# A change to a kernel

A Trainium2 kernel in raw Bass. Each change is traced through the code before it is run; then its result is given, and at the end why.

## The inputs

From the reference program:

~~~python
kernel_name = 'mk_vit_tower_d1_tok_img1024_r4_3bfeac'
~~~

The reference program's inputs, by name, type and shape:

~~~text
x: float32 [16, 4, 128, 256]
L0_tok_w1: float32 [32, 128]
L0_tok_b1: float32 [32]
L0_tok_w2: float32 [512, 32]
L0_tok_b2: float32 [512]
L0_attn_W_qkv: float32 [768, 256]
L0_attn_b_qkv: float32 [768]
L0_attn_W_o: float32 [256, 256]
L0_attn_b_o: float32 [256]
L0_ffn_gate_w: float32 [64, 256]
L0_ffn_gate_bias: float32 [64]
L0_ffn_eg_w: float32 [64, 128, 256]
L0_ffn_eu_w: float32 [64, 128, 256]
L0_ffn_ed_w: float32 [64, 256, 128]
L0_ffn_sg_w: float32 [256, 256]
L0_ffn_su_w: float32 [256, 256]
L0_ffn_sd_w: float32 [256, 256]
~~~

## The kernel

This version passes the check below. Parts that the changes do not touch are left out, as marked.

~~~python
import concourse.bass as bass
from concourse import mybir
from contextlib import ExitStack
F32 = mybir.dt.float32
BF16 = mybir.dt.bfloat16
I32 = mybir.dt.int32
ALU = mybir.AluOpType
ACT = mybir.ActivationFunctionType
AX = mybir.AxisListType.X
SP, PE, POOL = mybir.EngineType.SP, mybir.EngineType.PE, mybir.EngineType.Pool
SCALAR, VECTOR = mybir.EngineType.Activation, mybir.EngineType.DVE
P = 128
NB = 16
NG = 4
D = 256
KT = D // P
TOKENS = NB * P
HID = 32
HEADS, HD = 16, 16
GH = 4
NGRP = HEADS // GH
E, INTER, TOPK = 64, 128, 6
EG, TOPG = 8, 4
EPS = 1e-5
BIG = 3.0e38
NEG = -1.0e30
REGION = TOKENS + P
SLOTS = E * REGION
ROW = D + 2
W_AT, TO_AT = D, D + 1
NTILES = (TOKENS * TOPK - E) // P + E
U = 12
TURNS = -(-NTILES // U)
NT = TURNS * U
NTAB = NT + 2
RING = 8
NY = 4
NFIN = 6
NROW = 4
DEAD = 20
NOWHERE = 1 << 30
WCOLS = KT * 2 * INTER + D
_at = 0
C_AT = {}
# ... lines 45 to 48 left out
C_COLS = _at
def wait(eng, sem, n):
    if not isinstance(n, int) or n > 0:
        eng.wait_ge(sem, n)
def build(nc, x, w1t, b1, w2t, b2, wqkv, bqkv, wo, bo, gate, gbias, sgu, sd, wexp, const, out):
    ds = bass.ds
    slots_dram = nc.dram_tensor("slot_rows", (SLOTS + DEAD * P, ROW), F32, kind="Internal").ap()
    y_dram = nc.dram_tensor("y_rows", (TOKENS * TOPK + NY * P, D), F32, kind="Internal").ap()
    with ExitStack() as ctx:
        def sb(name, shape, dt=F32):
            return ctx.enter_context(nc.sbuf_tensor(name, shape, dt))
        def psum(name):
            return ctx.enter_context(nc.psum_tensor(name, [P, 512], F32))
        def sem(name):
            return ctx.enter_context(nc.semaphore(name))
        const_sb = sb("const_sb", [P, C_COLS])
        def c(name, rows=P):
            at, n = C_AT[name]
            return const_sb[0:rows, at:at + n]
# ... lines 68 to 73 left out
        w1_sb = sb("w1_sb", [P, HID])
        b1_sb = sb("b1_sb", [HID, 1])
# ... lines 76 to 78 left out
        bqkv_sb = sb("bqkv_sb", [P, 6])
        bv_wide = sb("bv_wide", [P, KT, P])
        wo_sb = sb("wo_sb", [P, KT, D])
# ... lines 82 to 88 left out
        xsum = sb("xsum", [P, NB])
        gel = sb("gel", [HID, 5, NB])
        wtok = sb("wtok", [P, NB, NG])
# ... lines 92 to 104 left out
        bq_small = sb("bq_small", [P, 2])
        bk_half = sb("bk_half", [P, 2, 2])
# ... lines 107 to 153 left out
        def row_of(img):
            n = img % NROW
            return row[:, n, :, :] if n < NROW - 2 else early_rows[:, n - NROW + 2, :, :]
# ... lines 157 to 160 left out
        at = NB * D
# ... lines 162 to 169 left out
        psQ, psO, psA, psX, psC = ps[0:4], ps[4], ps[5], ps[6], ps[7]
# ... lines 171 to 173 left out
        def S(name):
            if name not in s:
                s[name] = sem(name)
            return s[name]
        weights_in = {name: S(f"{name}_in") for name in ("w1", "b1", "w2", "b2", "wqkv", "bqkv", "wo", "bo", "gbias",
                                                         "gate", "sgu", "sd")}
# ... lines 180 to 202 left out
        def image_loop(eng, step, first, last):
            for b in range(first, last + 1):
                step(b, b % 2)
        PARTS = ((0, 4), (4, NB))
        ACT_SUMS = {-3: (0, 2), -2: (4, 5), -1: (6, 7, 8), 0: (9, 10, 12, 14)}
        DVE_SUMS = {-3: (1, 3), 0: (11, 13, 15)}
        TABLES = 4
        def has(b, lo=0, hi=NB - 1):
            return not isinstance(b, int) or lo <= b <= hi
# ... lines 212 to 227 left out
                    for v, m in zip(vals, most)]
        @block.sync
        def _(sp):
            for j in range(4):
                sp.dma_start(x_sb[:, j, :, :], x[j].rearrange("g c d -> c g d")).then_inc(x_in[j], 16)
                if j == 0:
                    sp.dma_start(w1_sb[:], w1t).then_inc(weights_in["w1"], 16)
                    sp.dma_start(b1_sb[:], b1).then_inc(weights_in["b1"], 16)
            sp.dma_start(w2_sb[:], w2t).then_inc(weights_in["w2"], 16)
            sp.dma_start(b2_sb[:], b2).then_inc(weights_in["b2"], 16)
            sp.dma_start(const_sb[:], const).then_inc(const_in, 16)
            sp.dma_start(wqkv_sb[:], wqkv).then_inc(weights_in["wqkv"], 16)
            sp.dma_start(bqkv_sb[:], bqkv).then_inc(weights_in["bqkv"], 16)
            sp.dma_start(wo_sb[:], wo).then_inc(weights_in["wo"], 16)
            sp.dma_start(bo_sb[:], bo.to_broadcast([P, D])).then_inc(weights_in["bo"], 16)
            for j in range(1, 4):
                sp.dma_start(x_sb[:, 4 * j:4 * j + 4, :, :].rearrange("p b g d -> p (b g) d"),
# ... lines 245 to 279 left out
        def _(pool):
# ... lines 281 to 285 left out
            def roots(lo, hi, n):
                nc.gpsimd.tensor_scalar(rv[:, lo:hi], mv[:, lo:hi, 1], EPS, None, ALU.add).then_inc(S("var_eps"), 1)
                pool.wait_ge(S("var_eps"), n)
                nc.gpsimd.tensor_tensor(rs[:, lo:hi], rv[:, lo:hi], minus_half[:, lo:hi], ALU.pow).then_inc(
                    S("root_ready"), 1)
            nc.gpsimd.memset(minus_half[:], -0.5).then_inc(S("half_set"), 1)
            pool.wait_ge(S("half_set"), 1)
            pool.wait_ge(S("var_ready"), 2)
            roots(0, 2, 1)
            pool.wait_ge(S("bias_joined"), 1)
            def step(b, par):
                v, e = b + 1, b - 3
                def scatter(choices):
                    for k in choices:
                        nc.gpsimd.indirect_dma_start(
                            out=slots_dram,
                            out_offset=bass.IndirectOffsetOnAxis(ap=slot_ix[:, e % NROW, k:k + 1], axis=0),
                            in_=row_of(e)[:, k, :], in_offset=None).then_inc(scattered[e % NROW], 16)
                if has(v):
                    pool.wait_ge(S("ln1_done"), v + 1)
                    nc.gpsimd.tensor_tensor(h_all[:, v, :], h_all[:, v, :], bo_sb[:], ALU.add).then_inc(
                        S("bias_added"), 1)
                if -2 < b <= NB:
                    pool.wait_ge(S("var_ready"), b + 4 if b < 0 else 2 * b + 4 if b <= 12 else b + 16)
                    roots(0 if has(b + 3) else 1, 2 if has(b - 1) else 1, b + 3)
                if has(e):
                    pool.wait_ge(S("row_ready"), e + 1)
                    pool.sem_inc(S("pool_step"), 1)
                    scatter(range(TOPK))
            image_loop(pool, step, -2, NB + 2)
            pool.wait_ge(S("tab_ready"), TABLES)
            def scatter_tile(i, q, t, tail):
                a = q % NY
# ... lines 319 to 329 left out
        def _(act):
            summed = [0]
            def sum_image(b):
                act.wait_ge(x_in[min(b, 3 + b // 4)], 16)
                if summed[0]:
                    act.wait_ge(S("sum_act"), summed[0])
                summed[0] += 1
                nc.scalar.activation(junk, x_sb[:, b, :, :].rearrange("p g d -> p (g d)"), ACT.Identity,
                                     accum_out=xsum[:, b:b + 1]).then_inc(S("sum_act"), 1)
            def mixing_tanh(part):
                lo, hi = PARTS[part]
                act.wait_ge(S("tok_hid"), 2 * part + 1)
                nc.scalar.activation(gel[:, 3, lo:hi], gel[:, 2, lo:hi], ACT.Tanh, scale=0.7978845608028654).then_inc(
                    S("tok_tanh"), 1)
            def mixing_exp(part):
                lo, hi = PARTS[part]
                act.wait_ge(S("tok_shift"), part + 1)
                nc.scalar.activation(wexpd[:, lo:hi, :], wshift[:, lo:hi, :], ACT.Exp).then_inc(S("tok_exp"), 1)
            for img in ACT_SUMS[-3]:
                sum_image(img)
            mixing_tanh(0)
            mixing_exp(0)
            act.wait_ge(weights_in["bqkv"], 16)
            def shared_tanh(j):
                for m in range(2):
                    act.wait_ge(S("gu_done"), 4 * j + m + 1)
                    wait(act, S("sh_chain"), 2 * (j - 1) + m + 1)
                    nc.scalar.activation(sth[:, m, :], psG[m][:], ACT.Tanh, scale=0.5).then_inc(S("gu_tanh"), 1)
            def step(b, par):
                a, v, cc, d, q = b + 2, b + 1, b - 1, b - 2, 1 - par
                if isinstance(b, int) and b in ACT_SUMS:
                    for img in ACT_SUMS[b][0:3 if b else 2]:
                        sum_image(img)
                if isinstance(b, int) and b == 1:
                    mixing_exp(1)
                def exp(img, g):
                    n, sp = NGRP * img + g, g % 2
                    act.wait_ge(S("nmax_ready"), n + 1)
                    wait(act, S("prob_transposed"), n - 1)
                    for j in range(GH):
                        last = nc.scalar.activation(prob[:, sp, j, :], psQ[g][:, j * P:(j + 1) * P], ACT.Exp,
                                                    bias=nmax[:, g, j:j + 1])
                    last.then_inc(S("exp_done"), 1)
# ... lines 373 to 384 left out
                def queries(m):
                    nc.scalar.activation(qt[:, par, m, :], psA[:, m * P:(m + 1) * P], ACT.Identity,
                                         bias=bq_small[:, m:m + 1], scale=HD ** -0.5).then_inc(S("q_ready"), 1)
# ... lines 388 to 390 left out
                if has(v):
                    act.wait_ge(S("v_done"), v + 1)
                    wait(act, S("pv_done"), NGRP * (v - 1))
                    nc.scalar.copy(vaug[:, q, :, 0:HD], psA[:, 0:D].rearrange("p (h d) -> p h d", d=HD)).then_inc(
                        S("v_ready"), 1)
                if has(b):
                    exp(b, 2)
                    exp(b, 3)
                if isinstance(b, int) and b == 0:
                    for img in ACT_SUMS[0][2:]:
                        sum_image(img)
                if has(d):
                    act.wait_ge(S("x2_transposed"), d + 1)
                    nc.scalar.copy(x2t_all[:, d, :], psX[:, 0:D]).then_inc(S("x2t_ready"), 1)
                if has(cc):
                    act.wait_ge(S("o_transposed"), cc + 1)
                    wait(act, S("proj_done"), cc)
                    nc.scalar.copy(ont[:].rearrange("p a k -> p (a k)"), psC[:, 0:D]).then_inc(S("ont_ready"), 1)
                if has(a):
                    act.wait_ge(S("xn_transposed"), a + 1)
                    wait(act, S("v_done"), a - 1)
                    nc.scalar.copy(xnt[:, par].rearrange("p a k -> p (a k)"), psA[:, 0:D]).then_inc(
                        S("xnt_ready"), 1)
                if has(d):
                    act.wait_ge(S("gate_done"), d + 1)
                    wait(act, S("score_read"), d)
                    nc.scalar.activation(gth[:], psX[:, 0:E], ACT.Tanh, scale=0.5).then_inc(S("gate_tanh"), 1)
                if has(b):
                    turn(2)
# ... lines 420 to 433 left out
                    act.wait_ge(S("pv_done"), NGRP * (b + 1))
                    wait(act, S("ot_turned"), b)
                    nc.scalar.copy(ot_sb[:].rearrange("p a k -> p (a k)"), psO[:]).then_inc(S("ot_ready"), 1)
                if isinstance(b, int) and b == 0:
                    mixing_tanh(1)
                if isinstance(b, int) and b == NB + 1:
                    shared_tanh(0)
            image_loop(act, step, -2, NB + 1)
# ... lines 442 to 471 left out
        def _(dve):
            tok = [0]
            def link(ins, chain, base, count):
                count[0] += 1
                ins.then_inc(S(chain), 1)
                dve.wait_ge(S(chain), base + count[0])
            def start(chain):
                dve.sem_clear(S(chain))
                return [0]
# ... lines 481 to 490 left out
            def sum_image(b):
                dve.wait_ge(x_in[min(b, 3 + b // 4)], 16)
                nc.vector.reduce_sum(xsum[:, b:b + 1], x_sb[:, b, :, :].rearrange("p g d -> p (g d)"),
                                     axis=AX).then_inc(S("sum_dve"), 1)
            def lk(ins):
                link(ins, "tok_chain", 0, tok)
            def hidden(part):
                lo, hi = PARTS[part]
                n, at = hi - lo, psC if part else psA
                dve.wait_ge(weights_in["b1"], 16)
                dve.wait_ge(S("tok_h"), part + 1)
                g = [gel[:, k, lo:hi] for k in range(5)]
                lk(nc.vector.tensor_scalar(g[0], at[0:HID, 0:n], 1.0 / D, b1_sb[:, 0:1], ALU.mult, ALU.add))
                lk(nc.vector.tensor_tensor(g[1], g[0], g[0], ALU.mult))
                lk(nc.vector.tensor_scalar(g[1], g[1], 0.044715, 1.0, ALU.mult, ALU.add))
                nc.vector.tensor_tensor(g[2], g[0], g[1], ALU.mult).then_inc(S("tok_hid"), 1)
                if part == 0:
                    dve.wait_ge(const_in, 16)
                    nc.vector.tensor_copy(ident_b[:], ident)
                    for k in range(GH):
                        nc.vector.tensor_copy(causal_b[:, k, :], c("causal"))
                    nc.vector.tensor_copy(before_b[:], c("before"))
                    nc.vector.tensor_copy(upto_b[:], c("upto", E)).then_inc(S("consts_ready"), 1)
            def gelu(part):
                lo, hi = PARTS[part]
                g = [gel[:, k, lo:hi] for k in range(5)]
                dve.wait_ge(S("tok_tanh"), part + 1)
                nc.vector.scalar_tensor_tensor(out=g[4], in0=g[3], scalar=1.0, in1=g[0],
                                               op0=ALU.add, op1=ALU.mult).then_inc(S("tok_hid"), 1)
            def weights(part):
                lo, hi = PARTS[part]
                n, at = hi - lo, psC if part else psA
                dve.wait_ge(S("tok_w"), part + 1)
                dve.wait_ge(weights_in["b2"], 16)
                lk(nc.vector.scalar_tensor_tensor(
                    out=wtok[:, lo:hi, :], in0=at[:, 0:NG * n].rearrange("p (g b) -> p b g", g=NG), scalar=0.5,
                    in1=b2_sb[:].unsqueeze(1).to_broadcast([P, n, NG]), op0=ALU.mult, op1=ALU.add))
                lk(nc.vector.tensor_reduce(wsm[:, 0, lo:hi], wtok[:, lo:hi, :], axis=AX, op=ALU.max))
                nc.vector.tensor_tensor(wshift[:, lo:hi, :], wtok[:, lo:hi, :],
                                        wsm[:, 0, lo:hi].unsqueeze(2).to_broadcast([P, n, NG]),
                                        ALU.subtract).then_inc(S("tok_shift"), 1)
                dve.wait_ge(S("tok_exp"), part + 1)
                lk(nc.vector.tensor_reduce(wsm[:, 1, lo:hi], wexpd[:, lo:hi, :], axis=AX, op=ALU.add))
                lk(nc.vector.reciprocal(wsm[:, 2, lo:hi], wsm[:, 1, lo:hi]))
                lk(nc.vector.tensor_tensor(wtok[:, lo:hi, :], wexpd[:, lo:hi, :],
                                           wsm[:, 2, lo:hi].unsqueeze(2).to_broadcast([P, n, NG]), ALU.mult))
            for img in DVE_SUMS[-3]:
                sum_image(img)
            hidden(0)
            gelu(0)
            weights(0)
            def image(t, img):
                return t[:, ds(img, 1), :].rearrange("p a d -> p (a d)")
            def mix(a, g):
                hb = image(h_all, a)
                xg = x_sb[:, ds(a, 1), g, :].rearrange("p a d -> p (a d)")
                wg = wtok[:, ds(a, 1), g:g + 1].rearrange("p a d -> p (a d)")
                if g == 0:
                    dve.sem_clear(S("mix_chain"))
                    nc.vector.tensor_scalar(hb, xg, wg, None, ALU.mult).then_inc(S("mix_chain"), 1)
                    return
                dve.wait_ge(S("mix_chain"), g)
                nc.vector.scalar_tensor_tensor(out=hb, in0=xg, scalar=wg, in1=hb, op0=ALU.mult,
                                               op1=ALU.add).then_inc(S("mix_chain"), 1)
            def apply(src, dst, which):
                return nc.vector.tensor_scalar(dst, src, mv[:, which, 0:1], rs[:, which:which + 1],
                                               ALU.subtract, ALU.mult)
# ... lines 558 to 566 left out
            def normalise(cc):
                dve.wait_ge(S("c2_chain"), cc + 1)
                wait(dve, S("o_transposed"), cc)
                nc.vector.tensor_tensor(o_sb[:].rearrange("p (h d) -> p h d", d=HD), o3[:, :, 0:HD],
                                        rden[:].unsqueeze(2).to_broadcast([P, HEADS, HD]), ALU.mult).then_inc(
                    S("o_ready"), 1)
            ROUTE = 12
            def route(d, q, k):
                if k == 0:
                    dve.sem_clear(S("g_chain"))
                    dve.wait_ge(S("gate_tanh"), d + 1)
                    nc.vector.scalar_tensor_tensor(out=score[:], in0=gth[:], scalar=0.5, in1=gbias_half[:],
                                                   op0=ALU.mult, op1=ALU.add).then_inc(S("score_read"), 1)
                    return
                if k == 1:
                    dve.wait_ge(S("score_read"), d + 1)
                else:
                    dve.wait_ge(S("g_chain"), k - 1)
                mk = masked[:, q, :]
                def done(ins):
                    ins.then_inc(S("g_chain"), 1)
                if k == 1:
                    done(nc.vector.tensor_reduce(gmx[:, 0:EG], score[:].rearrange("p (g e) -> p g e", g=EG),
                                                 axis=AX, op=ALU.max))
                elif k == 2:
                    done(nc.vector.max(gmx8[:], gmx[:]))
                elif k == 3:
                    done(nc.vector.match_replace(gmr[:], gmx8[:], gmx[:], -BIG))
                elif k == 4:
                    done(nc.vector.tensor_scalar(gsel[:], gmr[:, 0:EG], -BIG, None, ALU.is_equal))
                elif k == 5:
                    done(nc.vector.tensor_tensor(mk[:, 0:E].rearrange("p (g e) -> p g e", g=EG),
                                                 score[:].rearrange("p (g e) -> p g e", g=EG),
                                                 gsel[:].unsqueeze(2).to_broadcast([P, EG, EG]), ALU.mult))
                elif k == 6:
                    done(nc.vector.max(top8[:], mk))
                elif k == 7:
                    done(nc.vector.match_replace(topr[:], top8[:], mk, -BIG))
                elif k == 8:
                    nc.vector.tensor_scalar(sel_b[:, q, :], topr[:, 0:E], -BIG, None, ALU.is_equal).then_inc(
                        S("sel_ready"), 1)
                    done(nc.vector.reduce_sum(tsum[:], top8[:, 2:8], axis=AX))
                elif k == 9:
                    done(nc.vector.tensor_scalar(tsum[:], tsum[:], 1e-8, None, ALU.add))
                elif k == 10:
                    done(nc.vector.reciprocal(tinv[:, q:q + 1], tsum[:]))
                elif k == 11:
                    at = C_AT["dest"][0]
                    done(nc.vector.tensor_copy(
                        row_of(d)[:, :, TO_AT:TO_AT + 1].rearrange("p k o -> p (k o)").bitcast(I32),
                        const_sb[:, ds(at + TOPK * d, TOPK)].bitcast(I32)))
                elif k == ROUTE:
                    pass
            def place(d, q, k):
                if k == 0:
                    dve.sem_clear(S("d_chain"))
                    dve.wait_ge(S("pos_done"), d + 1)
                    nc.vector.tensor_tensor(key0[:], psC[:, 0:E], c("ebase"), ALU.add).then_inc(S("key_read"), 1)
                    nc.vector.tensor_tensor(selsum[:, 0:E], selsum[:, 0:E], sel_b[:, q, :], ALU.add).then_inc(
                        S("d_chain"), 1)
                elif k == 1:
                    dve.wait_ge(S("key_read"), d + 1)
                    nc.vector.tensor_tensor(key[:], key0[:], sel_b[:, q, :], ALU.mult).then_inc(S("d_chain"), 1)
                elif k == 2:
                    dve.wait_ge(S("d_chain"), 2)
                    nc.vector.max(key8[:], key[:]).then_inc(S("d_chain"), 1)
                elif k == 3:
                    dve.wait_ge(S("d_chain"), 3)
                    nc.vector.tensor_scalar(slot_ix[:, d % NROW, :], key8[:, 0:TOPK], 1.0, None, ALU.subtract)
                elif k == 4:
                    nc.vector.tensor_tensor(wjunk[:], key[:].unsqueeze(1).to_broadcast([P, TOPK, E]),
                                            key8[:, 0:TOPK].unsqueeze(2).to_broadcast([P, TOPK, E]),
                                            ALU.is_equal).then_inc(S("d_chain"), 1)
                elif k == 5:
                    dve.wait_ge(S("d_chain"), 4)
                    nc.vector.tensor_tensor(wjunk[:], wjunk[:], masked[:, q, 0:E].unsqueeze(1).to_broadcast([P, TOPK, E]),
                                            ALU.mult).then_inc(S("d_chain"), 1)
                elif k == 6:
                    dve.wait_ge(S("d_chain"), 5)
                    nc.vector.reduce_sum(wraw[:], wjunk[:], axis=AX).then_inc(S("d_chain"), 1)
                elif k == 7:
                    dve.wait_ge(S("d_chain"), 6)
                    nc.vector.tensor_scalar(row_of(d)[:, :, W_AT:W_AT + 1].rearrange("p k o -> p (k o)"), wraw[:],
                                            tinv[:, q:q + 1], None, ALU.mult).then_inc(S("row_ready"), 1)
            def shared_gate(j):
                for m in range(2):
                    dve.wait_ge(S("gu_tanh"), 2 * j + m + 1)
                    nc.vector.scalar_tensor_tensor(out=sth[:, m, :], in0=sth[:, m, :], scalar=1.0, in1=psG[m][:],
                                                   op0=ALU.add, op1=ALU.mult).then_inc(S("sh_mul"), 1)
            def shared_mul(j):
                for m in range(2):
                    dve.wait_ge(S("gu_done"), 4 * j + 3 + m)
                    dve.wait_ge(S("sh_mul"), 2 * j + m + 1)
                    wait(dve, S("shared_done"), 4 * (j - 1))
                    nc.vector.scalar_tensor_tensor(out=sht[:, j % 2, m, :], in0=sth[:, m, :], scalar=0.5,
                                                   in1=psU[m][:], op0=ALU.mult, op1=ALU.mult).then_inc(
                        S("sh_chain"), 1)
            def shared_out(j):
                for n in range(4):
                    hb = h_all[:, 4 * j + n, :]
                    dve.wait_ge(S("shared_done"), 4 * j + n + 1)
                    nc.vector.tensor_tensor(hb, hb, psD[n % 2][:, 0:D], ALU.add).then_inc(S("h2_ready"), 1)
            def step(b, par):
                a, v, cc, d, e, q = b + 3, b + 1, b - 1, b - 2, b - 3, 1 - par
                if isinstance(b, int) and b == 1:
                    weights(1)
                    dve.wait_ge(weights_in["gbias"], 16)
                    lk(nc.vector.tensor_scalar(gbias_half[:], gbias_sb[:], 0.5, None, ALU.add))
                if has(b):
# ... lines 676 to 684 left out
                    normalise(cc)
                if has(e):
                    place(e, q, 0)
                if has(a):
                    mix(a, 2)
                if has(e):
                    place(e, q, 1)
                if has(a):
                    mix(a, 3)
                if has(e):
                    for k in range(2, 8):
                        place(e, q, k)
                if isinstance(b, int) and b == 0:
                    for img in DVE_SUMS[0]:
                        sum_image(img)
                    hidden(1)
                lo, hi = 0 if has(a) else 1, 2 if has(cc) else 1
                ln = [0]
                def norm_step(ins):
                    ins.then_inc(S("ln_chain"), 1)
                    ln[0] += 1
                if has(d):
                    route(d, par, 0)
                if hi > lo:
                    dve.sem_clear(S("ln_chain"))
# ... lines 710 to 732 left out
                for w in range(lo, hi):
                    dve.wait_ge(S("ln_chain"), at)
                    nc.vector.bn_aggr(mv[:, w, :], st[:, w, :]).then_inc(S("var_ready"), 1)
                for k in range(ROUTE - 6):
                    if has(d):
                        route(d, par, k + 7)
                if has(a):
                    dve.wait_ge(S("root_ready"), b + 3)
                    wait(dve, S("xn_transposed"), a - 1)
                    apply(image(h_all, a), xn[:, q, :], 0).then_inc(S("ln1_done"), 1)
                if has(cc):
                    dve.wait_ge(S("root_ready"), b + 3)
                    wait(dve, scattered[cc % NROW], 16 * TOPK * (cc // NROW))
                    apply(image(h_all, cc).unsqueeze(1).to_broadcast([P, TOPK, D]), row_of(cc)[:, :, 0:D], 1).then_inc(S("x2_ready"), 1)
                if isinstance(b, int) and b == 0:
                    gelu(1)
                if isinstance(b, int) and b == NB + 1:
                    shared_gate(0)
                    shared_mul(0)
                if isinstance(b, int) and b == NB + 2:
                    shared_out(0)
            dve.wait_ge(weights_in["bqkv"], 16)
            nc.vector.tensor_scalar(bq_small[:], bqkv_sb[:, 0:2], HD ** -0.5, None, ALU.mult).then_inc(S("qk_bias"), 1)
            nc.vector.tensor_tensor(bk_half[:], bqkv_sb[:, 2:4].unsqueeze(2).to_broadcast([P, 2, 2]),
                                    c("half").unsqueeze(1).to_broadcast([P, 2, 2]), ALU.mult).then_inc(S("qk_bias"), 1)
            nc.vector.tensor_copy(bv_wide[:], bqkv_sb[:, 4:6].unsqueeze(2).to_broadcast([P, KT, P])).then_inc(
                S("bv_spread"), 1)
            for n in range(2):
                mix(n, 0)
                for g in range(1, NG):
                    mix(n, g)
                dve.wait_ge(S("mix_chain"), NG)
                nc.vector.bn_stats(st[:, n, :], image(h_all, n)).then_inc(S("ln_chain"), 1)
            for n in range(2):
                dve.wait_ge(S("ln_chain"), 2)
                nc.vector.bn_aggr(mv[:, n, :], st[:, n, :]).then_inc(S("var_ready"), 1)
            dve.wait_ge(S("root_ready"), 1)
            for n in range(2):
                apply(image(h_all, n), xn[:, n, :], n).then_inc(S("ln1_done"), 1)
            dve.wait_ge(weights_in["bo"], 16)
            dve.wait_ge(S("bv_projected"), 1)
            nc.vector.tensor_tensor(bo_sb[:], bo_sb[:], psC[:, 0:D], ALU.add).then_inc(S("bias_joined"), 1)
            image_loop(dve, step, -1, NB + 2)
            tn = [0]
            def lt(ins):
                link(ins, "t_chain", 0, tn)
# ... lines 779 to 863 left out
        def _(pe):
            def mm(*a, **k):
                return nc.tensor.matmul(*a, **k)
            def both(dst, lhs, rhs):
                for k in range(KT):
                    last = mm(dst, lhs(k), rhs(k), start=k == 0, stop=k == KT - 1)
                return last
            def mixing_in(part):
                lo, hi = PARTS[part]
                n, at = hi - lo, psC if part else psA
                pe.wait_ge(weights_in["w1"], 16)
                for name, sums in (("sum_act", ACT_SUMS), ("sum_dve", DVE_SUMS)):
                    pe.wait_ge(S(name), sum(img < hi for part_of in sums.values() for img in part_of))
                mm(at[0:HID, 0:n], w1_sb[:], xsum[:, lo:hi], start=True, stop=True).then_inc(S("tok_h"), 1)
            def mixing_out(part):
                lo, hi = PARTS[part]
                n, at = hi - lo, psC if part else psA
                pe.wait_ge(weights_in["w2"], 16)
                pe.wait_ge(S("tok_hid"), 2 * part + 2)
                for g in range(NG):
                    last = mm(at[:, g * n:(g + 1) * n], w2_sb[:, g, :], gel[:, 4, lo:hi], start=True, stop=True)
                last.then_inc(S("tok_w"), 1)
            mixing_in(0)
            mixing_out(0)
            pe.wait_ge(S("bv_spread"), 1)
            pe.wait_ge(weights_in["wo"], 16)
            both(psC[:, 0:D], lambda k: bv_wide[:, k, :], lambda k: wo_sb[:, k, :]).then_inc(S("bv_projected"), 1)
            pe.wait_ge(weights_in["wqkv"], 16)
            pe.wait_ge(S("consts_ready"), 1)
            def shared_up(j, m):
                if j:
                    if m < 2:
                        pe.wait_ge(S("sh_mul"), 2 * (j - 1) + m + 1)
                    else:
                        pe.wait_ge(S("sh_chain"), 2 * (j - 1) + m - 1)
                pe.wait_ge(S("x2t_ready"), 4 * j + 4)
                x4 = x2t_all[:, 4 * j:4 * j + 4, :]
                both((psG + psU)[m][:], lambda k: sgu_sb[:, k, m * P:(m + 1) * P],
                     lambda k: x4[:, :, k * P:(k + 1) * P]).then_inc(S("gu_done"), 1)
# ... lines 903 to 908 left out
            FIRST_CHUNK = {(NB, 1): 0, (NB, 3): 1, (NB + 1, 1): 2, (NB + 1, 2): 3, (NB + 2, 1): 4}
            def shared_between(b, k):
                part = FIRST_CHUNK.get((b, k)) if isinstance(b, int) else None
                if part == 4:
                    shared_down(0)
                elif part is not None:
                    shared_up(0, part)
            def step(b, par):
# ... lines 917 to 920 left out
                def scores(img, pair, p):
                    if pair == 0:
                        pe.wait_ge(S("k_ready"), 2 * img + 2)
                        pe.wait_ge(S("q_ready"), 2 * img + 2)
                    for i in range(2):
                        wait(pe, S("probt_ready"), NGRP * (img - 1) + 2 * pair + 1 + i)
                        mm(psQ[2 * pair + i][:], ident_b[:], causal_b[:].rearrange("p a k -> p (a k)"), start=True,
                           stop=False)
                    for m in range(2):
                        for i in range(2):
                            at = 32 * (2 * pair + i)
                            last = mm(psQ[2 * pair + i][:, m * 2 * P:(m + 1) * 2 * P], qt[at:at + 32, p, m, :],
                                      kpair[at:at + 32, p, m, :, :].rearrange("p a k -> p (a k)"),
                                      start=False, stop=m == 1)
                            if m == 1:
                                last.then_inc(S("scores_done"), 1)
# ... lines 937 to 942 left out
                def pv(g):
                    n, sp = NGRP * b + g, g % 2
                    pe.wait_ge(S("probt_ready"), n + 1)
                    if g == 0:
                        pe.wait_ge(S("v_ready"), b + 1)
                        wait(pe, S("ot_ready"), b)
                    for j in range(GH):
                        last = mm(psO[32 * j:32 * j + 32, g * P:(g + 1) * P], vaug[:, par, 2 * g + j % 2 + 8 * (j // 2), :],
                                  probt[:, sp, j, :], start=True, stop=True)
                    last.then_inc(S("pv_done"), 1)
                def two(dst, src, done):
                    for k in range(KT):
                        last = nc.tensor.transpose(dst[:, k * P:(k + 1) * P], src[:, k * P:(k + 1) * P], ident)
                    last.then_inc(S(done), 1)
# ... lines 957 to 971 left out
                if has(v):
                    pe.wait_ge(S("q_ready"), 2 * v + 2)
                    both(psA[:, 0:D], lambda k: xnt[:, q, k, :], lambda k: wqkv_sb[:, k, 2 * D:3 * D]).then_inc(
                        S("v_done"), 1)
                if has(e):
                    pe.wait_ge(S("sel_ready"), e + 1)
                    mm(psC[:, 0:E], before_b[:], sel_b[:, q, :], start=True, stop=False)
                    mm(psC[:, 0:E], ones_b[:], selsum[:, 0:E], start=False, stop=True).then_inc(S("pos_done"), 1)
                if has(b):
                    pv(0)
# ... lines 982 to 988 left out
                if has(cc):
                    pe.wait_ge(S("o_ready"), cc + 1)
                    wait(pe, S("key_read"), e + 1)
                    two(psC, o_sb, "o_transposed")
                if has(a):
                    pe.wait_ge(S("ln1_done"), a + 1)
                    wait(pe, S("v_ready"), a)
                    two(psA, xn[:, par, :], "xn_transposed")
                shared_between(b, 1)
                if isinstance(b, int) and b == 0:
                    mixing_in(1)
                if has(v):
                    scores(v, 0, q)
                if has(d):
                    pe.wait_ge(S("x2t_ready"), d + 1)
                    both(psX[:, 0:E], lambda k: x2t_all[:, d, k * P:(k + 1) * P], lambda k: gate_sb[:, k, :]).then_inc(
                        S("gate_done"), 1)
                if has(b):
# ... lines 1007 to 1020 left out
                if has(b):
                    pv(3)
                shared_between(b, 3)
                if isinstance(b, int) and b == 0:
                    mixing_out(1)
            image_loop(pe, step, -2, NB + 2)
            pe.wait_ge(S("row_ready"), NB)
            mm(psX[0:E, 0:1], selsum[:, 0:E], ones_b[:, 0:1], start=True, stop=True)
            mm(psX[0:E, 1:2], selsum[:, 1:E + 1], ones_b[:, 0:1], start=True, stop=True)
            mm(psX[0:1, E:2 * E], ones_b[:, 0:1], selsum[:, 0:E], start=True, stop=True).then_inc(S("t_count"), 1)
            shared_up(1, 0)
            pe.wait_ge(S("t_rows"), 1)
# ... lines 1033 to 1054 left out
                def slot_of(first, n):
                    row_at = slot_i[0:1, ds(first + 2, n)]
                    return loaded(row_at, PE, (RING - 1,) * n)
# ... lines 1058 to 1113 left out
_ARGS = ("x", "w1t", "b1", "w2t", "b2", "wqkv", "bqkv", "wo", "bo", "gate", "gbias", "sgu", "sd", "wexp",
         "const")
def kernel(x, L0_tok_w1, L0_tok_b1, L0_tok_w2, L0_tok_b2, L0_attn_W_qkv, L0_attn_b_qkv, L0_attn_W_o, L0_attn_b_o,
# ... lines 1117 to 1121 left out
    def rows(w):
        w = np.asarray(w)
        return np.ascontiguousarray(w.T.reshape(KT, P, w.shape[0]).transpose(1, 0, 2))
    const = np.zeros((P, C_COLS), np.float32)
    def put(name, v):
        at, n = C_AT[name]
        const[:, at:at + n] = v
# ... lines 1129 to 1134 left out
    at = (np.arange(NB)[None, :, None] * P + p[:, None, None]) * TOPK + np.arange(TOPK)
# ... lines 1136 to 1147 left out
    bqkv = np.asarray(L0_attn_b_qkv)
    bqkv = np.concatenate([bqkv[0:2 * D], bqkv[2 * D:][order]])
# ... lines 1150 to 1153 left out
        bqkv=np.ascontiguousarray(bqkv.reshape(6, P).T), wo=rows(np.asarray(L0_attn_W_o)[:, order]),
# ... lines 1155 to 1159 left out
    aps = [nc.dram_tensor(n, arrays[n].shape, mybir.dt.from_np(arrays[n].dtype), kind="ExternalInput").ap()
           for n in _ARGS]
    out = nc.dram_tensor("out", (TOKENS, D), F32, kind="ExternalOutput").ap()
# ... lines 1163 to 1166 left out
~~~

## The check

Each version is built for the chip and then run in the instruction-level simulator with its race detector on. The run must end, and the outputs must be finite and agree with the reference within bounds. A version can fail by a data race, a semaphore race, a deadlock, NaN or inf, wrong values, a read of memory that it has not written, or a refusal by the build. The simulator fills memory that was never written with NaN and refuses most reads of bytes that still belong to an earlier tile.

## Change 1, to the kernel above

~~~diff
--- before.py
+++ after.py
@@ -203,9 +203,14 @@
         def image_loop(eng, step, first, last):
             for b in range(first, last + 1):
                 step(b, b % 2)
-        PARTS = ((0, 4), (4, NB))
-        ACT_SUMS = {-3: (0, 2), -2: (4, 5), -1: (6, 7, 8), 0: (9, 10, 12, 14)}
-        DVE_SUMS = {-3: (1, 3), 0: (11, 13, 15)}
+        PARTS = ((0, 1), (1, 4), (4, 8), (8, 12), (12, NB))
+        PART_AT = {0: 2, 3: 3, 7: 4}
+        ACT_SUMS = {-3: (0, 1, 2), -1: (4, 5), 0: (8,), 1: (9,), 2: (10, 11), 3: (12,), 4: (13,), 5: (14,), 6: (15,)}
+        DVE_SUMS = {-3: (3,), -1: (6, 7)}
+        def part_at(part):
+            bank, col = ((psA, 0), (psX, 0), (psC, 0), (psC, E), (psC, E))[part]
+            n = PARTS[part][1] - PARTS[part][0]
+            return bank[0:HID, col:col + n], bank[:, col:col + NG * n]
         TABLES = 4
         def has(b, lo=0, hi=NB - 1):
             return not isinstance(b, int) or lo <= b <= hi
@@ -228,14 +233,17 @@
                     for v, m in zip(vals, most)]
         @block.sync
         def _(sp):
-            for j in range(4):
+            def load_image(j):
                 sp.dma_start(x_sb[:, j, :, :], x[j].rearrange("g c d -> c g d")).then_inc(x_in[j], 16)
-                if j == 0:
-                    sp.dma_start(w1_sb[:], w1t).then_inc(weights_in["w1"], 16)
-                    sp.dma_start(b1_sb[:], b1).then_inc(weights_in["b1"], 16)
+            load_image(0)
+            sp.dma_start(w1_sb[:], w1t).then_inc(weights_in["w1"], 16)
+            sp.dma_start(b1_sb[:], b1).then_inc(weights_in["b1"], 16)
             sp.dma_start(w2_sb[:], w2t).then_inc(weights_in["w2"], 16)
             sp.dma_start(b2_sb[:], b2).then_inc(weights_in["b2"], 16)
+            load_image(1)
             sp.dma_start(const_sb[:], const).then_inc(const_in, 16)
+            load_image(2)
+            load_image(3)
             sp.dma_start(wqkv_sb[:], wqkv).then_inc(weights_in["wqkv"], 16)
             sp.dma_start(bqkv_sb[:], bqkv).then_inc(weights_in["bqkv"], 16)
             sp.dma_start(wo_sb[:], wo).then_inc(weights_in["wo"], 16)
@@ -290,8 +298,9 @@
                     S("root_ready"), 1)
             nc.gpsimd.memset(minus_half[:], -0.5).then_inc(S("half_set"), 1)
             pool.wait_ge(S("half_set"), 1)
-            pool.wait_ge(S("var_ready"), 2)
-            roots(0, 2, 1)
+            for n in range(2):
+                pool.wait_ge(S("var_ready"), n + 1)
+                roots(n, n + 1, n + 1)
             pool.wait_ge(S("bias_joined"), 1)
             def step(b, par):
                 v, e = b + 1, b - 3
@@ -307,7 +316,7 @@
                         S("bias_added"), 1)
                 if -2 < b <= NB:
                     pool.wait_ge(S("var_ready"), b + 4 if b < 0 else 2 * b + 4 if b <= 12 else b + 16)
-                    roots(0 if has(b + 3) else 1, 2 if has(b - 1) else 1, b + 3)
+                    roots(0 if has(b + 3) else 1, 2 if has(b - 1) else 1, b + 4)
                 if has(e):
                     pool.wait_ge(S("row_ready"), e + 1)
                     pool.sem_inc(S("pool_step"), 1)
@@ -345,11 +354,11 @@
                 lo, hi = PARTS[part]
                 act.wait_ge(S("tok_shift"), part + 1)
                 nc.scalar.activation(wexpd[:, lo:hi, :], wshift[:, lo:hi, :], ACT.Exp).then_inc(S("tok_exp"), 1)
-            for img in ACT_SUMS[-3]:
-                sum_image(img)
+            sum_image(0)
             mixing_tanh(0)
+            sum_image(1)
             mixing_exp(0)
-            act.wait_ge(weights_in["bqkv"], 16)
+            sum_image(2)
             def shared_tanh(j):
                 for m in range(2):
                     act.wait_ge(S("gu_done"), 4 * j + m + 1)
@@ -357,11 +366,8 @@
                     nc.scalar.activation(sth[:, m, :], psG[m][:], ACT.Tanh, scale=0.5).then_inc(S("gu_tanh"), 1)
             def step(b, par):
                 a, v, cc, d, q = b + 2, b + 1, b - 1, b - 2, 1 - par
-                if isinstance(b, int) and b in ACT_SUMS:
-                    for img in ACT_SUMS[b][0:3 if b else 2]:
-                        sum_image(img)
-                if isinstance(b, int) and b == 1:
-                    mixing_exp(1)
+                if b == 1:
+                    mixing_exp(2)
                 def exp(img, g):
                     n, sp = NGRP * img + g, g % 2
                     act.wait_ge(S("nmax_ready"), n + 1)
@@ -396,9 +402,10 @@
                 if has(b):
                     exp(b, 2)
                     exp(b, 3)
-                if isinstance(b, int) and b == 0:
-                    for img in ACT_SUMS[0][2:]:
-                        sum_image(img)
+                for img in ACT_SUMS.get(b, ()):
+                    sum_image(img)
+                if b > 1 and b - 1 in PART_AT:
+                    mixing_exp(PART_AT[b - 1])
                 if has(d):
                     act.wait_ge(S("x2_transposed"), d + 1)
                     nc.scalar.copy(x2t_all[:, d, :], psX[:, 0:D]).then_inc(S("x2t_ready"), 1)
@@ -411,6 +418,9 @@
                     wait(act, S("v_done"), a - 1)
                     nc.scalar.copy(xnt[:, par].rearrange("p a k -> p (a k)"), psA[:, 0:D]).then_inc(
                         S("xnt_ready"), 1)
+                if b == -2:
+                    mixing_tanh(1)
+                    mixing_exp(1)
                 if has(d):
                     act.wait_ge(S("gate_done"), d + 1)
                     wait(act, S("score_read"), d)
@@ -434,8 +444,8 @@
                     act.wait_ge(S("pv_done"), NGRP * (b + 1))
                     wait(act, S("ot_turned"), b)
                     nc.scalar.copy(ot_sb[:].rearrange("p a k -> p (a k)"), psO[:]).then_inc(S("ot_ready"), 1)
-                if isinstance(b, int) and b == 0:
-                    mixing_tanh(1)
+                if b in PART_AT:
+                    mixing_tanh(PART_AT[b])
                 if isinstance(b, int) and b == NB + 1:
                     shared_tanh(0)
             image_loop(act, step, -2, NB + 1)
@@ -496,11 +506,11 @@
                 link(ins, "tok_chain", 0, tok)
             def hidden(part):
                 lo, hi = PARTS[part]
-                n, at = hi - lo, psC if part else psA
+                at = part_at(part)[0]
                 dve.wait_ge(weights_in["b1"], 16)
                 dve.wait_ge(S("tok_h"), part + 1)
                 g = [gel[:, k, lo:hi] for k in range(5)]
-                lk(nc.vector.tensor_scalar(g[0], at[0:HID, 0:n], 1.0 / D, b1_sb[:, 0:1], ALU.mult, ALU.add))
+                lk(nc.vector.tensor_scalar(g[0], at, 1.0 / D, b1_sb[:, 0:1], ALU.mult, ALU.add))
                 lk(nc.vector.tensor_tensor(g[1], g[0], g[0], ALU.mult))
                 lk(nc.vector.tensor_scalar(g[1], g[1], 0.044715, 1.0, ALU.mult, ALU.add))
                 nc.vector.tensor_tensor(g[2], g[0], g[1], ALU.mult).then_inc(S("tok_hid"), 1)
@@ -517,27 +527,29 @@
                 dve.wait_ge(S("tok_tanh"), part + 1)
                 nc.vector.scalar_tensor_tensor(out=g[4], in0=g[3], scalar=1.0, in1=g[0],
                                                op0=ALU.add, op1=ALU.mult).then_inc(S("tok_hid"), 1)
-            def weights(part):
+            def shift(part):
                 lo, hi = PARTS[part]
-                n, at = hi - lo, psC if part else psA
+                n, at = hi - lo, part_at(part)[1]
                 dve.wait_ge(S("tok_w"), part + 1)
                 dve.wait_ge(weights_in["b2"], 16)
                 lk(nc.vector.scalar_tensor_tensor(
-                    out=wtok[:, lo:hi, :], in0=at[:, 0:NG * n].rearrange("p (g b) -> p b g", g=NG), scalar=0.5,
+                    out=wtok[:, lo:hi, :], in0=at.rearrange("p (g b) -> p b g", g=NG), scalar=0.5,
                     in1=b2_sb[:].unsqueeze(1).to_broadcast([P, n, NG]), op0=ALU.mult, op1=ALU.add))
                 lk(nc.vector.tensor_reduce(wsm[:, 0, lo:hi], wtok[:, lo:hi, :], axis=AX, op=ALU.max))
                 nc.vector.tensor_tensor(wshift[:, lo:hi, :], wtok[:, lo:hi, :],
                                         wsm[:, 0, lo:hi].unsqueeze(2).to_broadcast([P, n, NG]),
                                         ALU.subtract).then_inc(S("tok_shift"), 1)
+            def weights(part):
+                lo, hi = PARTS[part]
+                n = hi - lo
                 dve.wait_ge(S("tok_exp"), part + 1)
                 lk(nc.vector.tensor_reduce(wsm[:, 1, lo:hi], wexpd[:, lo:hi, :], axis=AX, op=ALU.add))
                 lk(nc.vector.reciprocal(wsm[:, 2, lo:hi], wsm[:, 1, lo:hi]))
                 lk(nc.vector.tensor_tensor(wtok[:, lo:hi, :], wexpd[:, lo:hi, :],
                                            wsm[:, 2, lo:hi].unsqueeze(2).to_broadcast([P, n, NG]), ALU.mult))
-            for img in DVE_SUMS[-3]:
-                sum_image(img)
             hidden(0)
             gelu(0)
+            shift(0)
             weights(0)
             def image(t, img):
                 return t[:, ds(img, 1), :].rearrange("p a d -> p (a d)")
@@ -668,8 +680,9 @@
                     nc.vector.tensor_tensor(hb, hb, psD[n % 2][:, 0:D], ALU.add).then_inc(S("h2_ready"), 1)
             def step(b, par):
                 a, v, cc, d, e, q = b + 3, b + 1, b - 1, b - 2, b - 3, 1 - par
-                if isinstance(b, int) and b == 1:
-                    weights(1)
+                if b == 1:
+                    shift(2)
+                    weights(2)
                     dve.wait_ge(weights_in["gbias"], 16)
                     lk(nc.vector.tensor_scalar(gbias_half[:], gbias_sb[:], 0.5, None, ALU.add))
                 if has(b):
@@ -685,6 +698,10 @@
                     normalise(cc)
                 if has(e):
                     place(e, q, 0)
+                    if b in PART_AT:
+                        hidden(PART_AT[b])
+                    if b - 1 in PART_AT:
+                        shift(PART_AT[b - 1])
                 if has(a):
                     mix(a, 2)
                 if has(e):
@@ -694,10 +711,11 @@
                 if has(e):
                     for k in range(2, 8):
                         place(e, q, k)
-                if isinstance(b, int) and b == 0:
-                    for img in DVE_SUMS[0]:
+                if b == -1:
+                    for img in DVE_SUMS[-1]:
                         sum_image(img)
-                    hidden(1)
+                if b == 0:
+                    hidden(2)
                 lo, hi = 0 if has(a) else 1, 2 if has(cc) else 1
                 ln = [0]
                 def norm_step(ins):
@@ -737,38 +755,49 @@
                     if has(d):
                         route(d, par, k + 7)
                 if has(a):
-                    dve.wait_ge(S("root_ready"), b + 3)
+                    dve.wait_ge(S("root_ready"), b + 4)
                     wait(dve, S("xn_transposed"), a - 1)
                     apply(image(h_all, a), xn[:, q, :], 0).then_inc(S("ln1_done"), 1)
                 if has(cc):
-                    dve.wait_ge(S("root_ready"), b + 3)
+                    dve.wait_ge(S("root_ready"), b + 4)
                     wait(dve, scattered[cc % NROW], 16 * TOPK * (cc // NROW))
                     apply(image(h_all, cc).unsqueeze(1).to_broadcast([P, TOPK, D]), row_of(cc)[:, :, 0:D], 1).then_inc(S("x2_ready"), 1)
-                if isinstance(b, int) and b == 0:
-                    gelu(1)
+                if b in PART_AT:
+                    gelu(PART_AT[b])
+                if b > 1 and b - 1 in PART_AT:
+                    weights(PART_AT[b - 1])
                 if isinstance(b, int) and b == NB + 1:
                     shared_gate(0)
                     shared_mul(0)
                 if isinstance(b, int) and b == NB + 2:
                     shared_out(0)
-            dve.wait_ge(weights_in["bqkv"], 16)
-            nc.vector.tensor_scalar(bq_small[:], bqkv_sb[:, 0:2], HD ** -0.5, None, ALU.mult).then_inc(S("qk_bias"), 1)
-            nc.vector.tensor_tensor(bk_half[:], bqkv_sb[:, 2:4].unsqueeze(2).to_broadcast([P, 2, 2]),
-                                    c("half").unsqueeze(1).to_broadcast([P, 2, 2]), ALU.mult).then_inc(S("qk_bias"), 1)
-            nc.vector.tensor_copy(bv_wide[:], bqkv_sb[:, 4:6].unsqueeze(2).to_broadcast([P, KT, P])).then_inc(
-                S("bv_spread"), 1)
-            for n in range(2):
+            def first_norm(n):
                 mix(n, 0)
                 for g in range(1, NG):
                     mix(n, g)
                 dve.wait_ge(S("mix_chain"), NG)
                 nc.vector.bn_stats(st[:, n, :], image(h_all, n)).then_inc(S("ln_chain"), 1)
-            for n in range(2):
-                dve.wait_ge(S("ln_chain"), 2)
+                dve.wait_ge(S("ln_chain"), n + 1)
                 nc.vector.bn_aggr(mv[:, n, :], st[:, n, :]).then_inc(S("var_ready"), 1)
-            dve.wait_ge(S("root_ready"), 1)
-            for n in range(2):
+            def first_apply(n):
+                dve.wait_ge(S("root_ready"), n + 1)
                 apply(image(h_all, n), xn[:, n, :], n).then_inc(S("ln1_done"), 1)
+            first_norm(0)
+            for img in DVE_SUMS[-3]:
+                sum_image(img)
+            first_apply(0)
+            hidden(1)
+            dve.wait_ge(weights_in["bqkv"], 16)
+            nc.vector.tensor_scalar(bq_small[:], bqkv_sb[:, 0:2], HD ** -0.5, None, ALU.mult).then_inc(S("qk_bias"), 1)
+            nc.vector.tensor_tensor(bk_half[:], bqkv_sb[:, 2:4].unsqueeze(2).to_broadcast([P, 2, 2]),
+                                    c("half").unsqueeze(1).to_broadcast([P, 2, 2]), ALU.mult).then_inc(S("qk_bias"), 1)
+            gelu(1)
+            nc.vector.tensor_copy(bv_wide[:], bqkv_sb[:, 4:6].unsqueeze(2).to_broadcast([P, KT, P])).then_inc(
+                S("bv_spread"), 1)
+            shift(1)
+            weights(1)
+            first_norm(1)
+            first_apply(1)
             dve.wait_ge(weights_in["bo"], 16)
             dve.wait_ge(S("bv_projected"), 1)
             nc.vector.tensor_tensor(bo_sb[:], bo_sb[:], psC[:, 0:D], ALU.add).then_inc(S("bias_joined"), 1)
@@ -870,14 +899,14 @@
                 return last
             def mixing_in(part):
                 lo, hi = PARTS[part]
-                n, at = hi - lo, psC if part else psA
+                at = part_at(part)[0]
                 pe.wait_ge(weights_in["w1"], 16)
                 for name, sums in (("sum_act", ACT_SUMS), ("sum_dve", DVE_SUMS)):
                     pe.wait_ge(S(name), sum(img < hi for part_of in sums.values() for img in part_of))
-                mm(at[0:HID, 0:n], w1_sb[:], xsum[:, lo:hi], start=True, stop=True).then_inc(S("tok_h"), 1)
+                mm(at, w1_sb[:], xsum[:, lo:hi], start=True, stop=True).then_inc(S("tok_h"), 1)
             def mixing_out(part):
                 lo, hi = PARTS[part]
-                n, at = hi - lo, psC if part else psA
+                n, at = hi - lo, part_at(part)[1]
                 pe.wait_ge(weights_in["w2"], 16)
                 pe.wait_ge(S("tok_hid"), 2 * part + 2)
                 for g in range(NG):
@@ -885,10 +914,7 @@
                 last.then_inc(S("tok_w"), 1)
             mixing_in(0)
             mixing_out(0)
-            pe.wait_ge(S("bv_spread"), 1)
-            pe.wait_ge(weights_in["wo"], 16)
-            both(psC[:, 0:D], lambda k: bv_wide[:, k, :], lambda k: wo_sb[:, k, :]).then_inc(S("bv_projected"), 1)
-            pe.wait_ge(weights_in["wqkv"], 16)
+            mixing_in(1)
             pe.wait_ge(S("consts_ready"), 1)
             def shared_up(j, m):
                 if j:
@@ -975,6 +1001,10 @@
                         S("v_done"), 1)
                 if has(e):
                     pe.wait_ge(S("sel_ready"), e + 1)
+                    if b in PART_AT:
+                        mixing_in(PART_AT[b])
+                    if b - 1 in PART_AT:
+                        mixing_out(PART_AT[b - 1])
                     mm(psC[:, 0:E], before_b[:], sel_b[:, q, :], start=True, stop=False)
                     mm(psC[:, 0:E], ones_b[:], selsum[:, 0:E], start=False, stop=True).then_inc(S("pos_done"), 1)
                 if has(b):
@@ -989,14 +1019,21 @@
                 if has(cc):
                     pe.wait_ge(S("o_ready"), cc + 1)
                     wait(pe, S("key_read"), e + 1)
+                    if has(e) and b in PART_AT:
+                        pe.wait_ge(S("tok_hid"), 2 * PART_AT[b] + 1)
+                    if has(e) and b - 1 in PART_AT:
+                        pe.wait_ge(S("tok_shift"), PART_AT[b - 1] + 1)
                     two(psC, o_sb, "o_transposed")
                 if has(a):
                     pe.wait_ge(S("ln1_done"), a + 1)
                     wait(pe, S("v_ready"), a)
                     two(psA, xn[:, par, :], "xn_transposed")
                 shared_between(b, 1)
-                if isinstance(b, int) and b == 0:
-                    mixing_in(1)
+                if b == -2:
+                    mixing_out(1)
+                    pe.wait_ge(weights_in["wqkv"], 16)
+                if b == 0:
+                    mixing_in(2)
                 if has(v):
                     scores(v, 0, q)
                 if has(d):
@@ -1021,8 +1058,13 @@
                 if has(b):
                     pv(3)
                 shared_between(b, 3)
-                if isinstance(b, int) and b == 0:
-                    mixing_out(1)
+                if b == -2:
+                    pe.wait_ge(S("bv_spread"), 1)
+                    pe.wait_ge(weights_in["wo"], 16)
+                    both(psC[:, 0:D], lambda k: bv_wide[:, k, :], lambda k: wo_sb[:, k, :]).then_inc(
+                        S("bv_projected"), 1)
+                if b == 0:
+                    mixing_out(2)
             image_loop(pe, step, -2, NB + 2)
             pe.wait_ge(S("row_ready"), NB)
             mm(psX[0:E, 0:1], selsum[:, 0:E], ones_b[:, 0:1], start=True, stop=True)
~~~

### Trace

1. Hunks in order.
 - `PARTS` grows from 2 to 5; `PART_AT`, `part_at` and new `ACT_SUMS`/`DVE_SUMS` place parts in psA, psX, psC 0.., psC E...
 - SP: load order only; `x_in[j]` per image.
 - Pool: first roots become two calls; `root_ready`/`var_eps` targets move to `b + 4`.
 - ACT: sums interleaved up to b=6; the `bqkv` wait removed; tanh/exp of parts 1 to 4 moved.
 - DVE: `weights` split into `shift` and `weights`; first norms per image; parts 3 and 4 inside steps 3, 4, 7, 8.
 - PE: mixing matmuls moved; two new waits before `two(psC, ...)`; the bias projection moved to the end of b=-2.

2. Sums. ACT order is 0,1,2 | 4,5 (b=-1) | 8 | 9 | 10,11 | 12 | 13 | 14 | 15 (b=6). DVE order is 3 | 6,7 (b=-1). PE waits (`sum_act`, `sum_dve`): part 0 (1,0), part 1 (3,1), part 2 (5,3), part 3 (9,3), part 4 (13,3). Do the first k ACT increments cover exactly those images? Yes: both lists ascend, so each count is a prefix. `wait_ge(sem, 0)` passes immediately. Part 3 is read at b=3, after sum 11 at b=2; part 4 at b=7, after sum 15 at b=6.

3. `tok_hid` increments: hidden 0, gelu 0, hidden 1, gelu 1, hidden 2 and gelu 2 (b=0), hidden 3 and gelu 3 (b=3), hidden 4 and gelu 4 (b=7). All are on DVE, so 2p+1 and 2p+2 are unambiguous. `tok_shift` goes 1,2, then b=1, b=4, b=8; `tok_exp` goes 1, b=-2, b=1, b=4, b=8; `tok_w` goes 1, b=-2, b=0, b=4, b=8. At b=1, `b - 1 in PART_AT` holds, but `b > 1` or `has(e)` blocks the generic branch and the explicit part-2 branch runs. No part runs twice and none is missed.

4. Roots. The two initial calls give `root_ready` 1 and 2, and `var_eps` 1 and 2. Loop b=-1 gives 3, equal to `b + 4`; DVE waits for 3. `var_ready` is 2 after setup, 3 at b=-1, 4 at b=0, 6 at b=1, matching the unchanged Pool formula. Column n of `mv`, `rv`, `rs` is used by call n, and DVE rewrites `mv` column 0 only after `first_apply(0)` waited on the root. Clean.

5. Startup cycle? PE runs in(0), out(0), in(1), which needs sums 0..2 and 3. ACT issues 0, tanh 0, 1, exp 0, 2. DVE runs shift(0), weights(0), `first_norm(0)`, sum 3, `first_apply(0)`, hidden(1), gelu(1). gelu(1) needs `tok_tanh` 2, which ACT gives at b=-2 after the xnt copy; that copy needs `xn_transposed` 1, which PE gives after `ln1_done` 1 from `first_apply(0)`. PE's mixing_out(1) needs `tok_hid` 4, after gelu(1). shift(1) needs `tok_w` 2, exp(1) needs shift(1). `bv_spread` precedes shift(1), and the projection's `bv_projected` is waited only after `first_apply(1)`. `first_apply(1)` needs Pool's second root, which precedes `bias_joined` on Pool. The chain terminates.

6. Banks early. psA: part 0 is read by hidden(0) and shift(0); the transpose into psA waits `ln1_done` 1, later on DVE than both. psX: mixing_out(1) waits `tok_hid` 4, after hidden(1) read psX; shift(1) finishes before `first_norm(1)`, long before x2 work reaches psX. psC: the bias projection is read by `bias_joined`; part 2 at b=0 writes psC after PE waited `ln1_done` 3, raised by DVE step -1, after the join read. Part 2's shift at b=1 precedes `normalise`, whose `o_ready` gates the psC transpose.

7. Does part 3 collide with the position matmul in one bank? At b=3 PE writes psC[0:32, 64:68], then `psC[:, 0:E]` with start=True. The Trainium skill's PSUM page says `first_mm` clears bits over the bank, not data, so the finished columns survive; the second position matmul accumulates only on columns 0:64, whose bits its first just set. The reverse order never occurs inside the group.

8. Who else touches that bank while DVE reads? DVE place(0) waits `pos_done`, so PE has finished its group before key0 and hidden(3) read. The next PE write is `two(psC, ...)`, now behind `key_read` and `tok_hid >= 7`, the increment at hidden(3)'s end. At b=4, mixing_out(3) writes columns 64:80, shift(3) reads them, and the transpose waits `tok_shift >= 4`. For b=7 and 8: `tok_hid` 9, `tok_shift` 5. An earlier reader, ACT's ont copy, must finish before the position matmul wrote the same bank; the lines that carry that wait are left out, and the new writes stand after the same `sel_ready` wait.

9. Steady-state cycle? b=3: DVE's gelu(3) at step end waits tanh(3) at ACT's step end, which needs `pv_done` 16 from PE step 3; PE step 3 needs `ln1_done` 6, from DVE step 2. b=4: PE mixing_out(3) needs gelu(3) from DVE step 3. ACT exp(3) at b=4 needs shift(3), which follows place(0) and `normalise`; its printed predecessors are ot copies of step 3 and the position matmul. The x2t, ont and gate copies come later on ACT and are not printed as needed before place(0). `turn`, `nmax_of` and `den_of` are left out, so this is as far as it goes.

10. Use before weights? Image 4 mixes at b=1 after weights(2) at its head; image 8 at b=5 after weights(3) at b=4's end; image 12 at b=9 after weights(4) at b=8. Images 1 to 3 follow weights(1). `weights` ends in `lk`, so its result is waited for, as the VectorE read-after-write warning requires.

11. Removed waits. ACT's `bqkv` wait: printed `queries` reads `bq_small`, made by DVE after its own `bqkv` wait; `keys` is left out. `wqkv` is now waited at b=-2 before b=-1's printed v product; `wo` is waited before the projection.

12. `junk`: sums formerly ended at b=0 and now run to b=6. Its definition is among left-out lines, and it is used as a bare view, so its sharing with a later buffer is not decidable here; no printed line shows a collision.

13. Weighing: every printed count, bank and order closes. The riskiest new access is the mixing output inside psC during steps 3, 4, 7 and 8, closed by the new `tok_hid` and `tok_shift` waits before `two(psC, o_sb, ...)`. The remaining doubt is the longer life of `junk`. The forecast is a pass.

Verdict before the run: it passes the check (chance of passing: 73 in 100).

### Result

The version passed the check. It also gave the right result on a Trainium2 chip.

## Why change 1 passed

A near version deadlocked:

~~~text
DeadlockException: Deadlock detected!
simulate(): machine quiescent with 20 timeline(s) still parked — deadlock:
  core 0 I-1116: parked on SemWait { wait: SyncWait { sync_type: semaphore, id: 159, ant_name: Some("var_ready"), wait_mode: sem_ge_imm, wait_value: Some(6), wait_reg: None }, receive_overhead_ns: 35 }
  core 0 I-1845: parked on SemWait { wait: SyncWait { sync_type: semaphore, id: 144, ant_name: Some("nmax_ready"), wait_mode: sem_ge_imm, wait_value: Some(7), wait_reg: None }, receive_overhead_ns: 4 }
[cut]
~~~

From that version to this one:

~~~diff
--- before.py
+++ after.py
@@ -367,4 +367,6 @@
             def step(b, par):
                 a, v, cc, d, q = b + 2, b + 1, b - 1, b - 2, 1 - par
+                if b == 1:
+                    mixing_exp(2)
                 def exp(img, g):
                     n, sp = NGRP * img + g, g % 2
@@ -999,9 +1001,9 @@
                         S("v_done"), 1)
                 if has(e):
+                    pe.wait_ge(S("sel_ready"), e + 1)
                     if b in PART_AT:
                         mixing_in(PART_AT[b])
                     if b - 1 in PART_AT:
                         mixing_out(PART_AT[b - 1])
-                    pe.wait_ge(S("sel_ready"), e + 1)
                     mm(psC[:, 0:E], before_b[:], sel_b[:, q, :], start=True, stop=False)
                     mm(psC[:, 0:E], ones_b[:], selsum[:, 0:E], start=False, stop=True).then_inc(S("pos_done"), 1)
~~~

The easiest place to break is part 2, whose exponential must be issued apart from the others. In `step`, DVE at b=1 runs `shift(2)` and then `weights(2)`, which executes `dve.wait_ge(S("tok_exp"), part + 1)`, a wait for 3. The generic ACT branch, `if b > 1 and b - 1 in PART_AT`, cannot supply that increment: at b=1 it is false, and its first hit is b=4, for part 3. The only source is the line at the head of ACT's step, `if b == 1: mixing_exp(2)`.

The near version lacks that line. Its message fits. DVE would stop in step 1 before that step's statistics, so Pool parks on `var_ready` 6, which is `2 * b + 4` at b=1. ACT parks on `nmax_ready` 7, which is `n + 1` for image 1, g=2, in `exp(b, 2)`. DVE's own wait falls in the cut part, so its place is read from the code, not from the message. The moved `sel_ready` wait, the other difference, plays no part in this stop: it stands under `has(e)`, which is first true at b=3.

The line also stands early enough: at ACT's head it waits only for `tok_shift` 3, which DVE gives before it needs `tok_exp` 3. The deciding rule comes from the code: a wait needs an increment that is issued, and on ACT, a strict FIFO queue by the Trainium skill's PSUM page, ahead of anything that waits on the stopped engine.

The trace in hindsight. The forecast was right. Step 3 decided it: it counted `tok_exp` with its b=1 increment and saw that "the explicit part-2 branch runs". Step 13 instead named psC as the riskiest access; the near run broke at part 2.

A false statement, step 9: "its printed predecessors are ot copies of step 3 and the position matmul". In ACT's step 4 the printed `vaug` copy, `exp(b, 2)` and `exp(b, 3)` also precede `mixing_exp(3)`.

Steps 8, 9, 11 and 12 rested partly on left-out lines (PE's wait for the `ont` copy, `turn`, `keys`, the definition of `junk`). For step 8 printed lines help: `sel_ready` follows `gate_tanh`, which ACT issues after its `ont` copy of psC. The simulator pass and the separate chip result found no fault from these doubts.

To carry over. When a change splits work into parts issued from shared branches, list for each part the one line on each engine that issues it, and check any part the generic condition excludes, such as `b > 1` here, has its own line ahead of the waits that depend on it.
